# Normaliser of the linear attention in the eight-layer stack rewritten as a per-channel mean times one minus a reciprocal, with constant activation biases passed as immediates

A Trainium2 kernel in raw Bass, reviewed for correctness before it was run.

## The reference

~~~python
import numpy as np
import jax
import jax.numpy as jnp
def _softmax(x, axis=-1):
    return jax.nn.softmax(x, axis=axis)
def _gelu(x):
    return jax.nn.gelu(x, approximate=True)
def _silu(x):
    return jax.nn.silu(x)
def _sigmoid(x):
    return jax.nn.sigmoid(x)
def _layernorm(x, axis=-1, eps=1e-05):
    m = jnp.mean(x, axis=axis, keepdims=True)
    v = jnp.var(x, axis=axis, keepdims=True)
    return (x - m) / jnp.sqrt(v + eps)
def _scatter_add(tgt, idx, src, axis=0):
    return tgt.at[idx].add(src)
def _segment_sum(src, seg, n):
    return jax.ops.segment_sum(src, seg, n)
kernel_name = 'mk_adaln_d2_jaxref_r8_4b4669'
def setup_inputs(seed: int=0):
    np.random.seed(seed)
    _w = jnp.asarray
    def _L0_attn_setup():
        import jax, jax.numpy as jnp
        import numpy as np
        NUM_HEADS = 16
        VALUE_SIZE = 64
        MODEL_SIZE = 128
        BATCH = 4
        SEQ = 128
        key = jax.random.key(seed)
        ks = jax.random.split(key, 5)
        scale = 1.0 / np.sqrt(MODEL_SIZE)
        x = jax.random.normal(ks[0], (BATCH, SEQ, MODEL_SIZE), dtype=jnp.float32)
        w_q = jax.random.normal(ks[1], (MODEL_SIZE, NUM_HEADS * VALUE_SIZE), dtype=jnp.float32) * scale
        w_kv = jax.random.normal(ks[2], (MODEL_SIZE, NUM_HEADS * VALUE_SIZE), dtype=jnp.float32) * scale
        w_o = jax.random.normal(ks[3], (NUM_HEADS * VALUE_SIZE, MODEL_SIZE), dtype=jnp.float32) * scale
        k_weights = jax.random.normal(ks[4], (1, NUM_HEADS, 1, VALUE_SIZE), dtype=jnp.float32) * 0.02
        return {'x': x, 'w_q': w_q, 'w_kv': w_kv, 'w_o': w_o, 'k_weights': k_weights}
    _L0_attn_in = _L0_attn_setup()
    def _L0_ffn_setup():
        import jax, jax.numpy as jnp
        import numpy as np
        B, S, H, FF, E = (4, 512, 128, 512, 8)
        EPS = 1e-05
        key = jax.random.key(seed)
        ks = jax.random.split(key, 8)
        std = 0.02
        return {'x': jax.random.normal(ks[0], (B, S, H), jnp.float32), 'norm_weight': jnp.ones((H,), jnp.float32), 'router_w': jax.random.normal(ks[1], (E, H), jnp.float32) * std, 'router_b': jnp.zeros((E,), jnp.float32), 'fc1_w': jax.random.normal(ks[2], (E, FF, H), jnp.float32) * std, 'fc1_b': jnp.zeros((E, FF), jnp.float32), 'fc2_w': jax.random.normal(ks[3], (E, H, FF), jnp.float32) * std, 'fc2_b': jnp.zeros((E, H), jnp.float32)}
    _L0_ffn_in = _L0_ffn_setup()
    _L0_c = _w((lambda *s: np.random.randn(*s).astype(np.float32) * 0.05)(16, 128))
    _L0_wmod = _w((lambda *s: np.random.randn(*s).astype(np.float32) * 0.05)(128, 6 * 128) * 128 ** (-0.5))
    def _L1_attn_setup():
        import jax, jax.numpy as jnp
        import numpy as np
        B, H, D, K, F = (8, 16, 128, 64, 512)
        N, S = (4, 512)
        LN_EPS = 1e-06
        def _layer_norm(x, scale, bias):
            m = jnp.mean(x, axis=-1, keepdims=True)
            v = jnp.mean(jnp.square(x - m), axis=-1, keepdims=True)
            return (x - m) * jax.lax.rsqrt(v + LN_EPS) * scale + bias
        def _feature_map(x):
            return jax.nn.elu(x) + 1.0
        key = jax.random.key(seed)
        ks = jax.random.split(key, 9)
        w = lambda k, shape: jax.random.normal(k, shape, jnp.float32) * 0.02
        return {'x': jax.random.normal(ks[0], (N, S, D), jnp.float32), 'Wq': w(ks[1], (B, H, D, K)), 'bq': jnp.zeros((B, H, K), jnp.float32), 'Wk': w(ks[2], (B, H, D, K)), 'bk': jnp.zeros((B, H, K), jnp.float32), 'Wv': w(ks[3], (B, H, D, K)), 'bv': jnp.zeros((B, H, K), jnp.float32), 'Wo': w(ks[4], (B, H * K, D)), 'bo': jnp.zeros((B, D), jnp.float32), 'ln1_s': jnp.ones((B, D), jnp.float32), 'ln1_b': jnp.zeros((B, D), jnp.float32), 'W1': w(ks[5], (B, D, F)), 'b1': jnp.zeros((B, F), jnp.float32), 'W2': w(ks[6], (B, F, D)), 'b2': jnp.zeros((B, D), jnp.float32), 'ln2_s': jnp.ones((B, D), jnp.float32), 'ln2_b': jnp.zeros((B, D), jnp.float32)}
    _L1_attn_in = _L1_attn_setup()
    def _L1_ffn_setup():
        import jax, jax.numpy as jnp
        import numpy as np
        TOP_K = 2
        key = jax.random.key(seed)
        k1, k2, k3 = jax.random.split(key, 3)
        B, S, H, E = (4, 256, 128, 8)
        hidden_states = jax.random.normal(k1, (B, S, H), dtype=jnp.float32)
        Wg = jax.random.normal(k2, (H, E), dtype=jnp.float32) * H ** (-0.5)
        We = jax.random.normal(k3, (E, H, H), dtype=jnp.float32) * H ** (-0.5)
        be = jnp.zeros((E, H), dtype=jnp.float32)
        return {'hidden_states': hidden_states, 'Wg': Wg, 'We': We, 'be': be}
    _L1_ffn_in = _L1_ffn_setup()
    _L1_c = _w((lambda *s: np.random.randn(*s).astype(np.float32) * 0.05)(16, 128))
    _L1_wmod = _w((lambda *s: np.random.randn(*s).astype(np.float32) * 0.05)(128, 6 * 128) * 128 ** (-0.5))
    _d = {'L0_attn_x': _L0_attn_in['x'], 'L0_attn_w_q': _L0_attn_in['w_q'], 'L0_attn_w_kv': _L0_attn_in['w_kv'], 'L0_attn_w_o': _L0_attn_in['w_o'], 'L0_attn_k_weights': _L0_attn_in['k_weights'], 'L0_ffn_norm_weight': _L0_ffn_in['norm_weight'], 'L0_ffn_router_w': _L0_ffn_in['router_w'], 'L0_ffn_router_b': _L0_ffn_in['router_b'], 'L0_ffn_fc1_w': _L0_ffn_in['fc1_w'], 'L0_ffn_fc1_b': _L0_ffn_in['fc1_b'], 'L0_ffn_fc2_w': _L0_ffn_in['fc2_w'], 'L0_ffn_fc2_b': _L0_ffn_in['fc2_b'], 'L0_c': _L0_c, 'L0_wmod': _L0_wmod, 'L1_attn_Wq': _L1_attn_in['Wq'], 'L1_attn_bq': _L1_attn_in['bq'], 'L1_attn_Wk': _L1_attn_in['Wk'], 'L1_attn_bk': _L1_attn_in['bk'], 'L1_attn_Wv': _L1_attn_in['Wv'], 'L1_attn_bv': _L1_attn_in['bv'], 'L1_attn_Wo': _L1_attn_in['Wo'], 'L1_attn_bo': _L1_attn_in['bo'], 'L1_attn_ln1_s': _L1_attn_in['ln1_s'], 'L1_attn_ln1_b': _L1_attn_in['ln1_b'], 'L1_attn_W1': _L1_attn_in['W1'], 'L1_attn_b1': _L1_attn_in['b1'], 'L1_attn_W2': _L1_attn_in['W2'], 'L1_attn_b2': _L1_attn_in['b2'], 'L1_attn_ln2_s': _L1_attn_in['ln2_s'], 'L1_attn_ln2_b': _L1_attn_in['ln2_b'], 'L1_ffn_Wg': _L1_ffn_in['Wg'], 'L1_ffn_We': _L1_ffn_in['We'], 'L1_ffn_be': _L1_ffn_in['be'], 'L1_c': _L1_c, 'L1_wmod': _L1_wmod}
    _x0 = _d['L0_attn_x']
    _d['L0_attn_x'] = jax.random.normal(jax.random.fold_in(jax.random.key(seed), 1), (16, 256, 128), dtype=_x0.dtype)
    del _x0
    return _d
def reference(L0_attn_x, L0_attn_w_q, L0_attn_w_kv, L0_attn_w_o, L0_attn_k_weights, L0_ffn_norm_weight, L0_ffn_router_w, L0_ffn_router_b, L0_ffn_fc1_w, L0_ffn_fc1_b, L0_ffn_fc2_w, L0_ffn_fc2_b, L0_c, L0_wmod, L1_attn_Wq, L1_attn_bq, L1_attn_Wk, L1_attn_bk, L1_attn_Wv, L1_attn_bv, L1_attn_Wo, L1_attn_bo, L1_attn_ln1_s, L1_attn_ln1_b, L1_attn_W1, L1_attn_b1, L1_attn_W2, L1_attn_b2, L1_attn_ln2_s, L1_attn_ln2_b, L1_ffn_Wg, L1_ffn_We, L1_ffn_be, L1_c, L1_wmod):
    def _L0_attn_ref(x, w_q, w_kv, w_o, k_weights):
        import jax, jax.numpy as jnp
        import numpy as np
        NUM_HEADS = 16
        VALUE_SIZE = 64
        MODEL_SIZE = 128
        BATCH = 4
        SEQ = 128
        b, L, d = x.shape
        h, v = (NUM_HEADS, VALUE_SIZE)
        q = x @ w_q * (1.0 / jnp.sqrt(jnp.asarray(d, x.dtype)))
        q = q.reshape(b, L, h, v).transpose(0, 2, 1, 3)
        kv = (x @ w_kv).reshape(b, L, h, v).transpose(0, 2, 1, 3)
        k = kv * (1.0 + k_weights)
        logits = jnp.einsum('bhik,bhjk->bhij', q, k)
        mask = jnp.tril(jnp.ones((L, L), dtype=bool))
        logits = jnp.where(mask, logits, jnp.asarray(-1000000.0, logits.dtype))
        a = jax.nn.softmax(logits, axis=-1)
        y = jnp.einsum('bhij,bhjv->bhiv', a, kv)
        y = y.transpose(0, 2, 1, 3).reshape(b, L, h * v)
        return y @ w_o
    def _L0_ffn_ref(x, norm_weight, router_w, router_b, fc1_w, fc1_b, fc2_w, fc2_b):
        import jax, jax.numpy as jnp
        import numpy as np
        B, S, H, FF, E = (4, 512, 128, 512, 8)
        EPS = 1e-05
        b, s, h = x.shape
        T = b * s
        e = router_w.shape[0]
        cap = T // e
        x_flat = x.reshape(T, h)
        xn = x_flat * jax.lax.rsqrt(jnp.mean(x_flat * x_flat, axis=-1, keepdims=True) + EPS) * norm_weight
        logits = xn @ router_w.T + router_b
        probs = jax.nn.softmax(logits, axis=-1)
        gates, idx = jax.lax.top_k(probs.T, cap)
        xe = xn[idx]
        hmid = jnp.einsum('ech,efh->ecf', xe, fc1_w) + fc1_b[:, None, :]
        hmid = jax.nn.gelu(hmid, approximate=False)
        ye = jnp.einsum('ecf,ehf->ech', hmid, fc2_w) + fc2_b[:, None, :]
        flat_idx = idx.reshape(-1)
        weighted = (ye * gates[..., None]).reshape(-1, h)
        out = jnp.zeros((T, h), x.dtype).at[flat_idx].add(weighted)
        gate_sums = jnp.zeros((T, 1), x.dtype).at[flat_idx].add(gates.reshape(-1, 1))
        out = out / jnp.maximum(gate_sums, 1e-09)
        return out.reshape(b, s, h)
    def _L1_attn_ref(x, Wq, bq, Wk, bk, Wv, bv, Wo, bo, ln1_s, ln1_b, W1, b1, W2, b2, ln2_s, ln2_b):
        import jax, jax.numpy as jnp
        import numpy as np
        B, H, D, K, F = (8, 16, 128, 64, 512)
        N, S = (4, 512)
        LN_EPS = 1e-06
        def _layer_norm(x, scale, bias):
            m = jnp.mean(x, axis=-1, keepdims=True)
            v = jnp.mean(jnp.square(x - m), axis=-1, keepdims=True)
            return (x - m) * jax.lax.rsqrt(v + LN_EPS) * scale + bias
        def _feature_map(x):
            return jax.nn.elu(x) + 1.0
        n, s, _ = x.shape
        for i in range(B):
            residual = x
            Q = _feature_map(jnp.einsum('nsd,hdk->nshk', x, Wq[i]) + bq[i])
            Kf = _feature_map(jnp.einsum('nsd,hdk->nshk', x, Wk[i]) + bk[i])
            V = jnp.einsum('nsd,hdk->nshk', x, Wv[i]) + bv[i]
            KV = jnp.sum(Kf * V, axis=1)
            sumK = jnp.sum(Kf, axis=1)
            Z = 1.0 / (Q * sumK[:, None] + 1e-06)
            att = Q * KV[:, None] * Z
            att = att.reshape(n, s, H * K)
            y = jax.nn.gelu(att @ Wo[i] + bo[i])
            x = _layer_norm(y + residual, ln1_s[i], ln1_b[i])
            residual = x
            h = jax.nn.gelu(x @ W1[i] + b1[i])
            h = jax.nn.gelu(h @ W2[i] + b2[i])
            x = _layer_norm(h + residual, ln2_s[i], ln2_b[i])
        return x
    def _L1_ffn_ref(hidden_states, Wg, We, be):
        import jax, jax.numpy as jnp
        import numpy as np
        TOP_K = 2
        B, S, H = hidden_states.shape
        T = B * S
        x = hidden_states.reshape(T, H)
        probs = jax.nn.softmax(x @ Wg, axis=-1)
        top_vals, top_idx = jax.lax.top_k(probs, TOP_K)
        gates = top_vals / jnp.sum(top_vals, axis=-1, keepdims=True)
        expert_out = jnp.einsum('th,ehd->etd', x, We) + be[:, None, :]
        tok = jnp.arange(T)[:, None]
        sel = expert_out[top_idx, tok, :]
        out = jnp.sum(gates[..., None] * sel, axis=1)
        return out.reshape(B, S, H)
    x = L0_attn_x
    mod = (_silu(L0_c) @ L0_wmod).reshape(L0_c.shape[0], 6, 1, -1)
    sa, ca, ga, sb, cb, gb = (mod[:, 0], mod[:, 1], mod[:, 2], mod[:, 3], mod[:, 4], mod[:, 5])
    ga = (2 * (ga >= 0) - 1) * jnp.maximum(jnp.abs(ga), 0.25)
    gb = (2 * (gb >= 0) - 1) * jnp.maximum(jnp.abs(gb), 0.25)
    h = _layernorm(x, axis=-1) * (1 + ca) + sa
    x = x + ga * _L0_attn_ref(h, L0_attn_w_q, L0_attn_w_kv, L0_attn_w_o, L0_attn_k_weights)
    h = _layernorm(x, axis=-1) * (1 + cb) + sb
    x = x + gb * _L0_ffn_ref(h, L0_ffn_norm_weight, L0_ffn_router_w, L0_ffn_router_b, L0_ffn_fc1_w, L0_ffn_fc1_b, L0_ffn_fc2_w, L0_ffn_fc2_b)
    mod = (_silu(L1_c) @ L1_wmod).reshape(L1_c.shape[0], 6, 1, -1)
    sa, ca, ga, sb, cb, gb = (mod[:, 0], mod[:, 1], mod[:, 2], mod[:, 3], mod[:, 4], mod[:, 5])
    ga = (2 * (ga >= 0) - 1) * jnp.maximum(jnp.abs(ga), 0.25)
    gb = (2 * (gb >= 0) - 1) * jnp.maximum(jnp.abs(gb), 0.25)
    h = _layernorm(x, axis=-1) * (1 + ca) + sa
    x = x + ga * _L1_attn_ref(h, L1_attn_Wq, L1_attn_bq, L1_attn_Wk, L1_attn_bk, L1_attn_Wv, L1_attn_bv, L1_attn_Wo, L1_attn_bo, L1_attn_ln1_s, L1_attn_ln1_b, L1_attn_W1, L1_attn_b1, L1_attn_W2, L1_attn_b2, L1_attn_ln2_s, L1_attn_ln2_b)
    h = _layernorm(x, axis=-1) * (1 + cb) + sb
    x = x + gb * _L1_ffn_ref(h, L1_ffn_Wg, L1_ffn_We, L1_ffn_be)
    return x
_drawn_inputs = setup_inputs
def setup_inputs(seed=0):
    import zlib
    import numpy as np
    out = dict(_drawn_inputs(seed))
    spreads = {'L0_ffn_norm_weight': (1.0, 0.6),
     'L0_ffn_router_b': (0.0, 0.8),
     'L0_ffn_fc1_b': (0.0, 0.72),
     'L0_ffn_fc2_b': (0.0, 0.287),
     'L1_attn_bq': (0.0, 2.0),
     'L1_attn_bk': (0.0, 2.0),
     'L1_attn_bv': (0.0, 0.272),
     'L1_attn_bo': (0.0, 0.1),
     'L1_attn_ln1_s': (1.0, 0.2),
     'L1_attn_ln1_b': (0.0, 0.1),
     'L1_attn_b1': (0.0, 0.477),
     'L1_attn_b2': (0.0, 0.1),
     'L1_attn_ln2_s': (1.0, 0.2),
     'L1_attn_ln2_b': (0.0, 0.1),
     'L1_ffn_be': (0.0, 0.468)}
    factors = {'L0_attn_k_weights': 8.0,
     'L0_ffn_fc1_w': 3.565,
     'L0_ffn_fc2_w': 3.39,
     'L1_attn_Wq': 64.0,
     'L1_attn_Wk': 35.239}
    for name, (base, spread) in spreads.items():
        noise = np.random.default_rng([zlib.crc32(name.encode()), seed]).standard_normal(out[name].shape)
        drawn = base * np.exp(spread * noise) if base else spread * noise
        out[name] = jnp.asarray(drawn.astype(out[name].dtype))
    for name, factor in factors.items():
        out[name] = (out[name] * factor).astype(out[name].dtype)
    return out
~~~

## The kernel before

This version passed the check below.

Parts that the change does not touch are left out, as marked.

~~~python
from contextlib import ExitStack
import numpy as np
import concourse.bass as bass
from concourse import mybir
F32 = mybir.dt.float32
F32R = mybir.dt.float32r
BF16 = mybir.dt.bfloat16
I32 = mybir.dt.int32
U32 = mybir.dt.uint32
ALU = mybir.AluOpType
ACT = mybir.ActivationFunctionType
AX = mybir.AxisListType
P = 128
BATCH, SEQ, D = 16, 256, 128
TOKENS = BATCH * SEQ
TILES = TOKENS // P
HEADS, VAL = 16, 64
CH = HEADS * VAL
NC = CH // P
LAYERS = 8
FF = 512
NF = FF // P
EXPERTS = 8
CAP = TOKENS // EXPERTS
MASKED = -1.0e6
MOD_EPS = 1e-5
SA, CA, GA, SB, CB, GB = range(6)
# ... lines 28 to 50 left out
def setup_phase(nc, sem, d, g):
    with ExitStack() as ctx:
        sb = lambda n, s, t=F32: ctx.enter_context(nc.sbuf_tensor(n, s, t))
# ... lines 54 to 60 left out
        ct_ps = ctx.enter_context(nc.psum_tensor("ct_ps", [P, 2, BATCH], F32))
        mod_ps = ctx.enter_context(nc.psum_tensor("mod_ps", [P, 2, 6, BATCH], F32))
# ... lines 63 to 133 left out
def causal_attention_phase(nc, sem, d, g):
    with ExitStack() as ctx:
        sb = lambda n, s, t=F32: ctx.enter_context(nc.sbuf_tensor(n, s, t))
        ps = lambda n, s: ctx.enter_context(nc.psum_tensor(n, s, F32))
        QT = SEQ // P
# ... lines 139 to 175 left out
        PAIRS = HEADS // 2
# ... lines 177 to 477 left out
def router_phase(nc, sem, d, g):
    with ExitStack() as ctx:
        sb = lambda n, s, t=F32: ctx.enter_context(nc.sbuf_tensor(n, s, t))
        ps = lambda n, s: ctx.enter_context(nc.psum_tensor(n, s, F32))
        GT = 4
        TURNS = TILES // GT
# ... lines 484 to 530 left out
        def _(act):
            def modulate(n, s):
                act.wait_ge(c["x_turned"], n + 2)
                for k in range(2):
                    cols = slice(k * SEQ, (k + 1) * SEQ)
                    act.activation(h_t[:, s, cols], turned_x[s][:, cols], ACT.Identity, bias=g["mod"][:, 0, SB, bass.ds(2 * n + k, 1)],
                                   scale=g["mod"][:, 0, CB, bass.ds(2 * n + k, 1)]).then_inc(c["h_ready"], 1)
            def turn(n, s, more):
                if more:
# ... lines 540 to 598 left out
def select_phase(nc, sem, d, g):
    with ExitStack() as ctx:
        sb = lambda n, s, t=F32: ctx.enter_context(nc.sbuf_tensor(n, s, t))
        ps = lambda n, s: ctx.enter_context(nc.psum_tensor(n, s, F32))
        ET = [P, EXPERTS, TILES]
        QB = CAP // P
        VALS = 5
# ... lines 606 to 646 left out
        BITS = 30
# ... lines 648 to 652 left out
        def _(pool):
            pool.memset(ones[:], 1.0).then_inc(made, 1)
            pool.memset(before[:], 1.0).then_inc(made, 1)
            pool.memset(bit[:], 1 << (BITS - 1)).then_inc(made, 1)
            pool.memset(least[:], 0).then_inc(made, 1)
            pool.memset(zero[:], 0.0).then_inc(made, 1)
            pool.iota(column[:], pattern=[[1, P]], base=0, channel_multiplier=0, allow_small_or_imprecise_dtypes=True).then_inc(made, 1)
# ... lines 660 to 667 left out
        def _(act):
            act.wait_ge(sub_done, 1)
            act.activation(prob[:], shifted[:], ACT.Exp).then_inc(exp_done, 1)
        @block.vector
        def _(dve):
            by_tile = lambda t: t[:].rearrange("p e t -> p t e")
            flat = lambda t: t[:].rearrange("p e t -> p (e t)")
            over_tiles = lambda t: t.unsqueeze(2).broadcast_to(ET)
            dve.tensor_reduce(top[:], by_tile(prob), AX.X, ALU.max).then_inc(max_done, 1)
            dve.wait_ge(max_done, 1)
            dve.tensor_tensor(shifted[:], prob[:], top[:].unsqueeze(1).broadcast_to(ET), ALU.subtract).then_inc(sub_done, 1)
            dve.wait_ge(exp_done, 1)
            dve.tensor_reduce(total[:], by_tile(prob), AX.X, ALU.add).then_inc(sum_done, 1)
            dve.wait_ge(sum_done, 1)
            dve.reciprocal(top[:], total[:]).then_inc(inv_done, 1)
            dve.wait_ge(inv_done, 1)
            dve.tensor_tensor(prob[:], prob[:], top[:].unsqueeze(1).broadcast_to(ET), ALU.mult).then_inc(prob_done, 1)
            dve.wait_ge(prob_done, 1)
            dve.wait_ge(made, 8)
            with dve.Fori(0, BITS) as i:
                dve.wait_ge(c["least_ready"], i + 1)
                dve.wait_ge(c["bit_ready"], i + 1)
                dve.tensor_tensor(trial[:], least[:], bit[:], ALU.bitwise_or).then_inc(c["trial_ready"], 1)
                dve.wait_ge(c["trial_ready"], i + 2)
                dve.tensor_tensor(passed[:], prob[:], over_tiles(trial[:].bitcast(F32)), ALU.is_ge).then_inc(c["passed_ready"], 1)
# ... lines 693 to 697 left out
                dve.wait_ge(c["take_ready"], i + 2)
                dve.tensor_tensor(least[:], least[:], take[:], ALU.bitwise_or).then_inc(c["least_ready"], 1)
                dve.tensor_scalar(bit[:], bit[:], 1, None, ALU.logical_shift_right).then_inc(c["bit_ready"], 1)
            dve.wait_ge(c["least_ready"], BITS + 1)
# ... lines 702 to 731 left out
            dve.wait_ge(step, 14)
            dve.tensor_scalar(total[:], total[:], 1e-9, None, ALU.max).then_inc(step, 1)
            dve.wait_ge(step, 15)
            dve.reciprocal(g["inv_gates"][:], total[:]).then_inc(step, 1)
            dve.tensor_copy(part[0][:], prob[:]).then_inc(split_step, 1)
            dve.wait_ge(split_step, 1)
# ... lines 738 to 802 left out
def experts_phase(nc, sem, d, g):
    with ExitStack() as ctx:
        sb = lambda n, s, t=F32: ctx.enter_context(nc.sbuf_tensor(n, s, t))
        ps = lambda n, s: ctx.enter_context(nc.psum_tensor(n, s, F32))
        QB = CAP // P
# ... lines 808 to 834 left out
        def _(sp):
            sp.dma_start(bias[:, 0:CH], d["bk"]).then_inc(bias_in, 16)
            sp.dma_start(bias[:, CH:2 * CH], d["bq"]).then_inc(bias_in, 16)
            sp.dma_start(b1[:], d["fc1_b"]).then_inc(c["small_in"], 16)
            sp.dma_start(b2[:], d["fc2_b"].partition_broadcast(P)).then_inc(c["small_in"], 16)
# ... lines 840 to 845 left out
            for i in range(3):
                sp.dma_start(g["bias_dram"][:, i, :], part[i][:]).then_inc(parts_stored, 16)
            sp.wait_ge(c["zeroed"], 1)
            for q in range(4):
                sp.dma_start(g["sum_dram"].rearrange("(p t) d -> p t d", p=P)[:, 8 * q:8 * q + 8, :], zeros[:]).then_inc(c["cleared"], 16)
            sp.wait_ge(parts_stored, 48)
        @block.gpsimd
        def _(pool):
            pool.memset(zeros[:], 0.0).then_inc(c["zeroed"], 1)
            for e in range(EXPERTS):
                for b in range(QB):
# ... lines 857 to 869 left out
        def _(act):
# ... lines 871 to 878 left out
            for e in range(EXPERTS):
# ... lines 880 to 882 left out
                for j in range(NF):
                    act.wait_ge(c["h_filled"], NF * e + j + 1)
                    act.activation(hid[:, s, j, :], h_ps[j][:], ACT.Gelu, bias=b1[:, e, j:j + 1]).then_inc(c["h_ready"], 1)
        @block.vector
        def _(dve):
            dve.wait_ge(bias_in, 32)
            dve.tensor_scalar(bias[:], bias[:], 1.0, None, ALU.add).then_inc(split_step, 1)
            dve.wait_ge(split_step, 1)
            dve.tensor_copy(part[0][:], bias[:]).then_inc(split_step, 1)
            dve.wait_ge(split_step, 2)
            dve.tensor_tensor(rest[0][:], bias[:], part[0][:], ALU.subtract).then_inc(split_step, 1)
            dve.wait_ge(split_step, 3)
            dve.tensor_copy(part[1][:], rest[0][:]).then_inc(split_step, 1)
# ... lines 896 to 959 left out
def combine_phase(nc, sem, d, g):
    with ExitStack() as ctx:
        sb = lambda n, s, t=F32: ctx.enter_context(nc.sbuf_tensor(n, s, t))
        QX = BATCH // 4
# ... lines 964 to 967 left out
        gate = [ctx.enter_context(nc.psum_tensor(f"c_gate{i}", [P, 4, D], F32)) for i in range(QX)]
# ... lines 969 to 981 left out
        def _(act):
            for b in range(BATCH):
                act.activation(diag[:, b, :], g["ident"][:], ACT.Copy, scale=g["mod"][:, 0, GB, b:b + 1]).then_inc(diag_ready, 1)
        @block.vector
        def _(dve):
# ... lines 987 to 1002 left out
def stack_entry_phase(nc, sem, d, g):
    with ExitStack() as ctx:
        sb = lambda n, s, t=F32: ctx.enter_context(nc.sbuf_tensor(n, s, t))
        ps = lambda n, s: ctx.enter_context(nc.psum_tensor(n, s, F32))
        GT = 4
        TURNS = TILES // GT
# ... lines 1009 to 1031 left out
        def _(act):
            def modulate(n, s):
                act.wait_ge(c["x_turned"], n + 2)
                for k in range(2):
                    cols = slice(k * SEQ, (k + 1) * SEQ)
                    act.activation(h_t[:, s, cols], turned_x[s][:, cols], ACT.Identity, bias=g["mod"][:, 1, SA, bass.ds(2 * n + k, 1)],
                                   scale=g["mod"][:, 1, CA, bass.ds(2 * n + k, 1)]).then_inc(c["h_ready"], 1)
            def turn(n, s, more):
                if more:
# ... lines 1041 to 1077 left out
                pe.wait_ge(c["state_ready"], n + 1)
                for i in range(GT):
                    last = pe.transpose(turned_h[s][:, i, :], h_t[:, s, i * P:(i + 1) * P], g["ident"][:])
                last.then_inc(c["h_turned"], 1)
            pe.wait_ge(started, 1)
            turn_x(0, 0)
            paired_turns(pe, TURNS, turn)
def stack_phase(nc, sem, d, g):
    UNIT = 4 * P
    UNITS = LAYERS * (TOKENS // UNIT)
    PER = TOKENS // UNIT
    GROUPS = ((0, 3), (3, 6), (6, 8))
    LN_EPS, Z_EPS = 1e-6, 1e-6
    with ExitStack() as ctx:
        sb = lambda n, s, t=F32: ctx.enter_context(nc.sbuf_tensor(n, s, t))
        ps = lambda n, s: ctx.enter_context(nc.psum_tensor(n, s, F32))
        raw_qk = sb("t_raw_qk", [P, 2, CH])
        raw_v = sb("t_raw_v", [P, NC, D])
        raw_o = sb("t_raw_o", [P, NC, D])
        raw_1 = sb("t_raw_1", [P, FF])
        raw_2 = sb("t_raw_2", [P, NF, D])
        raw_ln = sb("t_raw_ln", [P, 2, D])
        raw_b3 = sb("t_raw_b3", [3, 2 * CH], BF16)
        wqk_hi = sb("t_wqk_hi", [P, 2, CH], F32R)
        wqk_lo = sb("t_wqk_lo", [P, 2, CH], F32R)
        wv = sb("t_wv", [P, NC, D])
        bv = sb("t_bv", [P, NC])
        bv_dot = sb("t_bv_dot", [P, NC])
        wo = sb("t_wo", [P, NC, D])
        w1_hi = sb("t_w1_hi", [P, FF], F32R)
        w1_lo = sb("t_w1_lo", [P, FF], F32R)
        w2 = sb("t_w2", [P, NF, D])
        b3 = sb("t_b3", [P, 2 * CH], BF16)
        ones_b = sb("t_ones_b", [P, 4 * P], BF16)
        ln_eps = sb("t_ln_eps", [P, 4])
        minus_one = sb("t_minus_one", [P, 1])
        z_eps = sb("t_z_eps", [P, 1])
        params = sb("t_params", [P, LAYERS, 10])
        bv_all = sb("t_bv_all", [P, LAYERS, NC])
        x_hi = sb("t_x_hi", [P, 2, UNIT], F32R)
        x_lo = sb("t_x_lo", [P, 2, UNIT], F32R)
        exp_k = sb("t_exp_k", [P, CH])
        exp_q = sb("t_exp_q", [P, 2 * UNIT])
        feat_k = sb("t_feat_k", [P, 4, CH])
        feat_q = sb("t_feat_q", [P, 2, NC, UNIT])
        kv = sb("t_kv", [P, 2, 2, NC])
        kv_b = sb("t_kv_b", [P, 2, NC])
        kv_out = sb("t_kv_out", [P, 2, 2, NC])
        sum_k = sb("t_sum_k", [P, 2, 2, NC])
        junk = sb("t_junk", [P, 3, D])
        recip = sb("t_recip", [P, 2, 2 * UNIT])
        y1 = sb("t_y1", [P, UNIT])
        x1 = sb("t_x1", [P, 2, UNIT])
        x1_hi = sb("t_x1_hi", [P, UNIT], F32R)
        x1_lo = sb("t_x1_lo", [P, UNIT], F32R)
        hid = sb("t_hid", [P, NF, UNIT])
        y2 = sb("t_y2", [P, UNIT])
        carrier = sb("t_carrier", [P, 4])
        pool_carrier = sb("t_pool_carrier", [P, 5])
        stats = sb("t_stats", [P, 2, 4, 6])
        moments = sb("t_moments", [P, 2, 4, 2])
        var_eps = sb("t_var_eps", [P, 2, 4, 1])
        rstd = sb("t_rstd", [P, 2, 4, 1])
        k_ps = ps("t_k_ps", [P, CH])
        q_ps = ps("t_q_ps", [P, 2 * UNIT])
        sum_ps = ps("t_sum_ps", [P, 512])
        o_ps = ps("t_o_ps", [P, UNIT])
        m0 = ps("t_m0", [P, UNIT])
        m1 = ps("t_m1", [P, UNIT])
        names = ("k_filled k_exp k_ready q_filled q_exp q_less_one q_ready sums_filled sums_drained kv_biased kv_ready "
                 "ln_ready recip_ready att_ready o_filled y1_ready z1_ready z1_turned bn1_done stats1_ready var1_ready rstd1_ready "
                 "n1_ready n1_turned x1_ready x1_hi_ready x1_split w1_filled hid_ready w2_filled y2_ready z2_ready z2_turned "
                 "bn2_done stats2_ready var2_ready rstd2_ready n2_ready n2_turned state_t_ready state_ready x_hi_ready x_split "
                 "wqk_hi_ready wqk_ready b3_ready bv_dot_ready wv_ready bv_ready wo_ready w1_hi_ready w1_ready w2_ready "
                 "raw_qk_in raw_v_in raw_o_in raw_1_in raw_2_in").split()
        c = {n: sem("t_" + n) for n in names}
        zeroed, const_in, free_seen = sem("t_zeroed"), sem("t_const_in"), sem("t_free_seen")
        block = ctx.enter_context(nc.Block())
        layer_of = lambda u: u >> 3
        place_of = lambda u: u & 7
        def run(eng, step):
            for t in range(4):
# ... lines 1160 to 1199 left out
        def _(pe):
            pe.wait_ge(zeroed, 3)
            ident = g["ident"][:]
            def keys(t, s, q):
                pe.wait_ge(c["k_ready"], 4 * t + q + 1)
                for half in range(2):
                    out, cols = k_ps[:, half * 512:(half + 1) * 512], slice(half * 512, (half + 1) * 512)
# ... lines 1207 to 1210 left out
                    last = pe.matmul(out, ones_b[:, 0:P], b3[:, cols], start=False, stop=True)
                last.then_inc(c["k_filled"], 1)
            def queries(t, s, q):
                pe.wait_ge(c["q_ready"], 4 * t + q + 1)
                for k in range(2):
                    out = q_ps[:, k * UNIT:(k + 1) * UNIT]
# ... lines 1217 to 1220 left out
                    last = pe.matmul(out, b3[:, CH + lo:CH + lo + P], ones_b[:], start=False, stop=True)
                last.then_inc(c["q_filled"], 1)
            def sums(t, n, k):
                if k == 0:
                    pe.wait_ge(c["k_ready"], 4 * t + 2 * n + 3)
                pe.wait_ge(c["sums_drained"], 6 * t + 3 * n + k + 1)
                for at, chunk in enumerate(range(*GROUPS[k])):
                    for i in range(2):
                        rows = g["state"][:, bass.ds(place_of(t) * 4 + 2 * n + i, 1), :]
                        last = pe.matmul(sum_ps[:, at * (D + 1):(at + 1) * (D + 1)], feat_k[:, 2 * n + i, chunk * P:(chunk + 1) * P],
                                         rows, start=(i == 0), stop=(i == 1))
                last.then_inc(c["sums_filled"], 1)
            def project(u, s, q):
                pe.wait_ge(c["att_ready"], 4 * u + q + 2)
# ... lines 1235 to 1241 left out
            def first_feed_forward(t, j):
# ... lines 1243 to 1246 left out
                else:
                    pe.wait_ge(c["hid_ready"], 4 * (t - 3) + max(j, 1))
                pe.matmul(bank[:], w1_hi[:, cols], x1_hi[:], start=True, stop=False)
                pe.matmul(bank[:], w1_hi[:, cols], x1_lo[:], start=False, stop=False)
# ... lines 1251 to 1324 left out
                        last = pe.transpose(m0[:, i * P:(i + 1) * P], y2[:, i * P:(i + 1) * P], ident)
                    last.then_inc(c["n2_turned"], 1)
                if B:
                    project(t - 1, 1 - s, 1)
                if A:
                    queries(t, s, 3)
                if B:
                    project(t - 1, 1 - s, 2)
            run(pe, step)
        @block.scalar
        def _(act):
            act.wait_ge(const_in, 32)
            act.wait_ge(zeroed, 7)
            def param(u, k):
                layer = layer_of(u)
                if not isinstance(layer, int):
                    layer = nc.s_assert_within(layer, 0, LAYERS - 1, skip_runtime_bounds_check_because="units end at 63")
                return params[:, bass.ds(layer, 1), k]
            def split_x(t, s):
                act.wait_ge(c["state_t_ready"], t + 2)
                act.activation(x_hi[:, s, :].unsqueeze(1), g["state_t"][:, bass.ds(place_of(t), 1), :], ACT.Copy).then_inc(c["x_hi_ready"], 1)
            def swap(layer, k):
                act.wait_ge(c["raw_qk_in"], 48 * layer + 49)
                act.activation(wqk_hi[:, k, :], raw_qk[:, k, :], ACT.Copy).then_inc(c["wqk_hi_ready"], 1)
            def exp_keys(t, q):
                act.wait_ge(c["k_filled"], 4 * t + q + 2)
                act.wait_ge(c["k_ready"], 4 * t + q + 1)
                act.activation(exp_k[:], k_ps[:], ACT.Exp, bias=minus_one[:, 0:1]).then_inc(c["k_exp"], 1)
            def exp_queries(t, q):
                act.wait_ge(c["q_filled"], 4 * t + q + 2)
                act.wait_ge(c["q_ready"], 4 * t + q + 1)
                act.activation(exp_q[:], q_ps[:], ACT.Exp, bias=minus_one[:, 0:1]).then_inc(c["q_exp"], 1)
            def log_z(u, s, q):
                if q == 0:
                    act.wait_ge(c["kv_ready"], u + 2)
                act.wait_ge(c["att_ready"], 4 * u + q)
                for k in range(2):
                    for n in range(2):
                        chunk, cols = 2 * q + k, slice(n * SEQ, (n + 1) * SEQ)
                        last = act.activation(recip[:, q % 2, k * UNIT + n * SEQ:k * UNIT + (n + 1) * SEQ],
                                              feat_q[:, s, chunk, cols], ACT.Ln, bias=z_eps[:, 0:1],
                                              scale=sum_k[:, s, n, chunk:chunk + 1])
                last.then_inc(c["ln_ready"], 1)
            def exp_z(u, q):
                act.wait_ge(c["ln_ready"], 4 * u + q + 2)
                act.activation(recip[:, q % 2, :], recip[:, q % 2, :], ACT.Exp, scale=-1.0).then_inc(c["recip_ready"], 1)
            def step(t, at, closing=None, opening=None):
                s = at % 2
                A, B, C, Dn, E = (active(at, k) for k in range(5))
                if at == 0:
                    act.preload_act_table_set("natural_log_exp_and_others")
                    swap(0, 0)
                    swap(0, 1)
                    split_x(0, 0)
# ... lines 1379 to 1386 left out
                if E:
                    if active(at, 5):
                        act.wait_ge(c["state_ready"], t - 5 + 2 + PER)
                    act.wait_ge(c["w2_filled"], t - 4 + 2)
                    act.activation(y2[:], m0[:], ACT.Gelu_apprx_tanh, bias=param(t - 4, 5)).then_inc(c["y2_ready"], 1)
                if C:
                    act.wait_ge(c["o_filled"], 4 * (t - 2) + 5)
                    act.activation(y1[:], o_ps[:], ACT.Gelu_apprx_tanh, bias=param(t - 2, 0)).then_inc(c["y1_ready"], 1)
                if Dn:
                    for j in range(NF):
                        act.wait_ge(c["w1_filled"], 4 * (t - 3) + j + 2)
                        act.activation(hid[:, j, :], (m1, m0)[j % 2][:], ACT.Gelu_apprx_tanh, bias=param(t - 3, 1 + j)).then_inc(c["hid_ready"], 1)
                if A or B:
                    act.preload_act_table_set("natural_log_exp_and_others")
# ... lines 1401 to 1413 left out
                if C:
                    act.wait_ge(c["n1_turned"], t - 2 + 2)
                    act.activation(x1[:, s, :], m1[:], ACT.Identity, bias=param(t - 2, 7), scale=param(t - 2, 6)).then_inc(c["x1_ready"], 1)
                if A:
                    exp_queries(t, 2)
# ... lines 1419 to 1425 left out
                if E:
                    act.wait_ge(c["n2_turned"], t - 4 + 2)
                    act.activation(g["state_t"][:, bass.ds(place_of(t - 4), 1), :], m0[:].unsqueeze(1), ACT.Identity,
                                   bias=param(t - 4, 9), scale=param(t - 4, 8)).then_inc(c["state_t_ready"], 1)
                if A:
                    exp_queries(t, 3)
                    if closing is not None:
                        swap(closing, 1)
            run(act, step)
        @block.vector
        def _(dve):
            dve.wait_ge(const_in, 32)
            dve.wait_ge(zeroed, 7)
            def swap(layer, k):
                cols = slice(k * CH, (k + 1) * CH)
                dve.wait_ge(c["raw_qk_in"], 48 * layer + 49)
                dve.tensor_copy(b3[0:3, cols], raw_b3[:, cols]).then_inc(c["b3_ready"], 1)
                dve.wait_ge(c["wqk_hi_ready"], 2 * layer + k + 2)
                dve.tensor_tensor(wqk_lo[:, k, :], raw_qk[:, k, :], wqk_hi[:, k, :].bitcast(F32), ALU.subtract).then_inc(c["wqk_ready"], 1)
            def swap_v(layer):
                dve.wait_ge(c["raw_v_in"], 32 * layer + 33)
                for k in range(NC):
                    dve.tensor_tensor_reduce(junk[:, 0, :], raw_v[:, k, :], raw_ln[:, 1, :], 1.0, 0.0, ALU.mult, ALU.add,
                                             bv_dot[:, k:k + 1]).then_inc(c["bv_dot_ready"], 1)
                    dve.wait_ge(c["bv_dot_ready"], NC * layer + k + 2)
                layer_bv = bv_all[:, bass.ds(layer, 1), :] if not isinstance(layer, int) else bv_all[:, layer:layer + 1, :]
                dve.tensor_tensor(bv[:].unsqueeze(1), bv_dot[:].unsqueeze(1), layer_bv, ALU.add).then_inc(c["bv_ready"], 1)
                dve.wait_ge(c["bv_ready"], layer + 2)
            def feature_k(t, q):
                dve.wait_ge(c["k_exp"], 4 * t + q + 2)
                dve.scalar_tensor_tensor(feat_k[:, q, :], exp_k[:], 1.0, k_ps[:], ALU.min, ALU.max).then_inc(c["k_ready"], 1)
            def feature_q(t, s, q):
                dve.wait_ge(c["q_exp"], 4 * t + q + 2)
                dve.tensor_scalar(exp_q[:], exp_q[:], 1.0, -1.0, ALU.min, ALU.add).then_inc(c["q_less_one"], 1)
                dve.wait_ge(c["q_less_one"], 4 * t + q + 2)
                dve.scalar_tensor_tensor(feat_q[:, s, 2 * q:2 * q + 2, :], exp_q[:].rearrange("p (k t) -> p k t", k=2), 1.0,
                                         q_ps[:].rearrange("p (k t) -> p k t", k=2), ALU.add, ALU.max).then_inc(c["q_ready"], 1)
            def attention(u, s, q):
                if q == 0:
                    dve.wait_ge(c["kv_ready"], u + 2)
                dve.wait_ge(c["recip_ready"], 4 * u + q + 2)
                for k in range(2):
                    for n in range(2):
                        chunk, cols = 2 * q + k, slice(n * SEQ, (n + 1) * SEQ)
                        a = feat_q[:, s, chunk, cols]
                        last = dve.scalar_tensor_tensor(a, a, kv_out[:, s, n, chunk:chunk + 1],
                                                        recip[:, q % 2, k * UNIT + n * SEQ:k * UNIT + (n + 1) * SEQ],
                                                        ALU.mult, ALU.mult)
                last.then_inc(c["att_ready"], 1)
            def sums(t, s, n, k):
                lo, hi = GROUPS[k]
                dve.wait_ge(c["sums_filled"], 6 * t + 3 * n + k + 2)
                dve.tensor_copy(sum_k[:, s, n, lo:hi].unsqueeze(2),
                                sum_ps[:, 0:(hi - lo) * (D + 1)].rearrange("p (k c) -> p k c", c=D + 1)[:, :, D:D + 1])
                for i, chunk in enumerate(range(lo, hi)):
                    last = dve.tensor_tensor_reduce(junk[:, i, :], sum_ps[:, i * (D + 1):i * (D + 1) + D], wv[:, chunk, :], 1.0, 0.0,
                                                    ALU.mult, ALU.add, kv[:, s, n, chunk:chunk + 1])
                last.then_inc(c["sums_drained"], 1)
            def layernorm_stats(u, j, bank, turned, bn_done, stats_ready):
                dve.wait_ge(turned, u + 2)
# ... lines 1486 to 1496 left out
            def step(t, at, closing=None, opening=None):
# ... lines 1498 to 1516 left out
                    feature_q(t, s, 0)
                if B:
                    sums(t - 1, 1 - s, 1, 1)
                if C:
                    layernorm_stats(t - 2, 0, m1, c["z1_turned"], c["bn1_done"], c["stats1_ready"])
                if E:
                    layernorm_stats(t - 4, 1, m0, c["z2_turned"], c["bn2_done"], c["stats2_ready"])
                if A:
                    feature_k(t, 1)
                if B:
                    sums(t - 1, 1 - s, 1, 2)
                    dve.wait_ge(c["sums_drained"], 6 * (t - 1) + 7)
                    dve.tensor_tensor(kv_b[:], sum_k[:, 1 - s, :, :], bv[:].unsqueeze(1).broadcast_to([P, 2, NC]), ALU.mult).then_inc(c["kv_biased"], 1)
                    dve.wait_ge(c["kv_biased"], t - 1 + 2)
                    dve.tensor_tensor(kv_out[:, 1 - s, :, :], kv[:, 1 - s, :, :], kv_b[:], ALU.add).then_inc(c["kv_ready"], 1)
                if opening is not None:
                    swap_v(opening)
                if A:
                    feature_q(t, s, 1)
                if C:
                    normalise(t - 2, 0, m1, y1, c["rstd1_ready"], c["n1_ready"])
                if A:
                    dve.wait_ge(c["wv_ready"], layer_of(t) + 2)
                    sums(t, s, 0, 0)
                if B:
                    attention(t - 1, 1 - s, 0)
                if A:
# ... lines 1544 to 1559 left out
                    feature_k(t, 3)
                    if closing is not None:
                        swap(closing, 0)
                    feature_q(t, s, 3)
                    if closing is not None:
                        swap(closing, 1)
            run(dve, step)
        @block.gpsimd
        def _(pool):
            pool.memset(ones_b[:], 1.0).then_inc(zeroed, 1)
            pool.memset(b3[:], 0.0).then_inc(zeroed, 1)
            pool.memset(ln_eps[:], LN_EPS).then_inc(zeroed, 1)
            pool.memset(minus_one[:], -1.0).then_inc(zeroed, 1)
            pool.memset(z_eps[:], Z_EPS).then_inc(zeroed, 1)
            pool.memset(carrier[:], 0.0).then_inc(zeroed, 1)
            pool.memset(pool_carrier[:], 0.0).then_inc(zeroed, 1)
            pool.wait_ge(zeroed, 7)
            def carry(k):
                pool.tensor_tensor(pool_carrier[:, k:k + 1], ln_eps[:, 0:1], ln_eps[:, 0:1], ALU.add)
            def copy(out, in_):
                return pool.tensor_scalar(out, in_, 1.0, 0.0, ALU.mult, ALU.add)
            def swap_wo(layer):
                pool.wait_ge(c["raw_o_in"], 16 * layer + 17)
                carry(0)
                copy(wo[:], raw_o[:]).then_inc(c["wo_ready"], 1)
            def swap_wv(layer):
                pool.wait_ge(c["raw_v_in"], 32 * layer + 33)
                pool.tensor_tensor(wv[:], raw_v[:], raw_ln[:, 0:1, :].broadcast_to([P, NC, D]), ALU.mult).then_inc(c["wv_ready"], 1)
            def swap_w1(layer):
                pool.wait_ge(c["raw_1_in"], 16 * layer + 17)
# ... lines 1590 to 1606 left out
            def step(t, at, opening=None):
# ... lines 1608 to 1612 left out
                if opening is not None:
                    pool.wait_ge(c["sums_drained"], 6 * (t - 1) + 7)
                    swap_wv(opening)
                if active(at, 0) and at != UNITS - 1:
# ... lines 1617 to 1649 left out
def stack_exit_phase(nc, sem, d, g):
    with ExitStack() as ctx:
        GT = 4
        TURNS = TILES // GT
        gated = ctx.enter_context(nc.sbuf_tensor("x_gated", [P, 2, GT * P], F32))
        turned = [ctx.enter_context(nc.psum_tensor(f"x_turned{i}", [P, GT, D], F32)) for i in range(2)]
# ... lines 1656 to 1682 left out
def top2_phase(nc, sem, d, g):
    with ExitStack() as ctx:
        sb = lambda n, s, t=F32: ctx.enter_context(nc.sbuf_tensor(n, s, t))
        ps = lambda n, s: ctx.enter_context(nc.psum_tensor(n, s, F32))
        GT = 4
        TURNS = TILES // GT
        ROW = [P, GT, EXPERTS]
# ... lines 1690 to 1734 left out
        STEPS = 17
# ... lines 1736 to 1746 left out
        def _(pool):
# ... lines 1748 to 1752 left out
            with pool.Fori(0, TURNS // 2) as m:
                for s in range(2):
                    n = 2 * m + s
                    x = g["x"][:, bass.ds(n * GT, GT), :]
                    for k in range(2):
# ... lines 1758 to 1761 left out
                        pool.wait_ge(c["added"], 2 * (2 * n + k) + 2)
                        pool.tensor_tensor(part, part, bias[:, s, 2 * k:2 * k + 2, :], ALU.add).then_inc(c["added"], 1)
                        pool.wait_ge(c["added"], 2 * (2 * n + k) + 3)
                        pool.tensor_tensor(part, part,
# ... lines 1766 to 1770 left out
        def _(act):
            act.wait_ge(w_in, 32)
            act.activation(w_hi[:], w_raw[:], ACT.Copy).then_inc(w_hi_ready, 1)
            for b in range(BATCH):
                act.activation(diag[:, b, :], g["ident"][:], ACT.Copy, scale=g["mod"][:, 1, GB, b:b + 1]).then_inc(diag_ready, 1)
            for q in range(BATCH // 4):
                act.wait_ge(gate_filled, q + 1)
                act.activation(gate_row[:, 4 * q:4 * q + 4, :], out_ps[q // 2][:, q % 2, :, :], ACT.Copy).then_inc(gate_copied, 1)
            def modulate(n, s):
                act.wait_ge(c["h_filled"], n + 2)
                for k in range(2):
                    cols = slice(k * SEQ, (k + 1) * SEQ)
                    act.activation(h[:, cols], h_ps[:, cols], ACT.Identity, bias=g["mod"][:, 1, SB, bass.ds(2 * n + k, 1)],
                                   scale=g["mod"][:, 1, CB, bass.ds(2 * n + k, 1)]).then_inc(c["h_ready"], 1)
                act.wait_ge(c["h_ready"], 2 * n + 3)
                act.activation(h_hi[:, s, :], h[:], ACT.Copy).then_inc(c["h_hi_ready"], 1)
            def turn(n, s, more):
                act.wait_ge(c["shifted"], n + 2)
                act.activation(exps[:], rest[:], ACT.Exp).then_inc(c["exp_ready"], 1)
                if more:
                    modulate(n + 1, 1 - s)
# ... lines 1792 to 1794 left out
                act.wait_ge(c["x_added"], n + 1)
                act.activation(bias[:, s, :, :], bias_ps[:], ACT.Copy).then_inc(c["bias_ready"], 1)
            modulate(0, 0)
            paired_turns(act, TURNS, turn)
        @block.vector
        def _(dve):
# ... lines 1801 to 1810 left out
            def gates(n):
# ... lines 1812 to 1814 left out
                dve.wait_ge(c["logits_filled"], n + 2)
                dve.tensor_reduce(top[:], logits_ps[:], AX.X, ALU.max).then_inc(c["gate_step"], 1)
                done(1)
                dve.tensor_tensor(rest[:], logits_ps[:], over(top), ALU.subtract).then_inc(c["shifted"], 1)
                dve.wait_ge(c["exp_ready"], n + 2)
                dve.tensor_reduce(first_val[:], exps[:], AX.X, ALU.max).then_inc(c["gate_step"], 1)
                done(2)
                dve.tensor_tensor(equal[:], exps[:], over(first_val), ALU.is_ge).then_inc(c["gate_step"], 1)
                done(3)
                dve.tensor_tensor(key[:], equal[:], ranks, ALU.mult).then_inc(c["gate_step"], 1)
                done(4)
                dve.tensor_reduce(last_key[:], key[:], AX.X, ALU.max).then_inc(c["gate_step"], 1)
                done(5)
                dve.tensor_tensor(first[:], key[:], over(last_key), ALU.is_ge).then_inc(c["gate_step"], 1)
                done(6)
                dve.scalar_tensor_tensor(rest[:], first[:], -2.0, exps[:], ALU.mult, ALU.add).then_inc(c["gate_step"], 1)
                done(7)
                dve.tensor_reduce(second_val[:], rest[:], AX.X, ALU.max).then_inc(c["gate_step"], 1)
                done(8)
                dve.tensor_tensor(equal[:], rest[:], over(second_val), ALU.is_ge).then_inc(c["gate_step"], 1)
                dve.tensor_tensor(gate_sum[:], first_val[:], second_val[:], ALU.add).then_inc(c["gate_step"], 1)
                done(10)
                dve.tensor_tensor(key[:], equal[:], ranks, ALU.mult).then_inc(c["gate_step"], 1)
                dve.reciprocal(top[:], gate_sum[:]).then_inc(c["gate_step"], 1)
                done(12)
                dve.tensor_reduce(last_key[:], key[:], AX.X, ALU.max).then_inc(c["gate_step"], 1)
                done(13)
                dve.tensor_tensor(second[:], key[:], over(last_key), ALU.is_ge).then_inc(c["gate_step"], 1)
# ... lines 1843 to 1935 left out
def fresh_semaphores(nc, phases):
    with ExitStack() as ctx:
        used = []
        def sem(name):
            used.append(ctx.enter_context(nc.semaphore(name)))
# ... lines 1941 to 1947 left out
def program(nc, d, out):
    with ExitStack() as ctx:
        sb = lambda n, s, t=F32: ctx.enter_context(nc.sbuf_tensor(n, s, t))
        g = {
# ... lines 1952 to 1960 left out
            "picked_in": [ctx.enter_context(nc.semaphore(f"e_picked_in{i}")) for i in range(EXPERTS)],
            "added": [ctx.enter_context(nc.semaphore(f"e_added{i}")) for i in range(EXPERTS)],
            "tokens_dram": nc.dram_tensor("tokens_dram", (TOKENS, D), F32, kind="Internal").ap(),
            "sum_dram": nc.dram_tensor("sum_dram", (TOKENS, D), F32, kind="Internal").ap(),
            "bias_dram": nc.dram_tensor("bias_dram", (LAYERS, 3, 2 * CH), BF16, kind="Internal").ap(),
        }
        def block0(sem):
            setup_phase(nc, sem, d, g)
            causal_attention_phase(nc, sem, d, g)
            with ExitStack() as ctx:
                local = lambda n, s, t=F32: ctx.enter_context(nc.sbuf_tensor(n, s, t))
# ... lines 1972 to 1979 left out
        def block1(sem):
            with ExitStack() as ctx:
                local = lambda n, s: ctx.enter_context(nc.sbuf_tensor(n, s, F32))
# ... lines 1983 to 2017 left out
def kernel(**inputs):
# ... lines 2019 to 2024 left out
    args = {n: nc.dram_tensor("in_" + n, a.shape, _mybir.dt.from_np(a.dtype), kind="ExternalInput").ap()
            for n, a in arrays.items()}
    out = nc.dram_tensor("out", (TILES, P, D), _mybir.dt.float32, kind="ExternalOutput").ap()
# ... lines 2028 to 2031 left out
~~~

## The change

The attention output q·KV/(q·sumK + eps) is rewritten as (1 − 1/(1 + q·sumK/eps))·KV/sumK. ScalarE takes Ln with scale sumK/eps and bias 1, then Exp of the negative. VectorE finishes with one single-tensor `tensor_scalar`, using a precomputed column `neg_mean`, in place of a two-tensor operation. ScalarE can start as soon as `z_scale` exists, under a new semaphore `scale_ready`, and the constant bias tiles `minus_one` and `z_eps` give way to immediates.

~~~diff
--- before.py
+++ after.py
@@ -1086,9 +1086,9 @@
     UNIT = 4 * P
     UNITS = LAYERS * (TOKENS // UNIT)
     PER = TOKENS // UNIT
     GROUPS = ((0, 3), (3, 6), (6, 8))
-    LN_EPS, Z_EPS = 1e-6, 1e-6
+    LN_EPS, Z_EPS, LEAST_SUM = 1e-6, 1e-6, 1e-30
     with ExitStack() as ctx:
         sb = lambda n, s, t=F32: ctx.enter_context(nc.sbuf_tensor(n, s, t))
         ps = lambda n, s: ctx.enter_context(nc.psum_tensor(n, s, F32))
         raw_qk = sb("t_raw_qk", [P, 2, CH])
@@ -1109,10 +1109,8 @@
         w2 = sb("t_w2", [P, NF, D])
         b3 = sb("t_b3", [P, 2 * CH], BF16)
         ones_b = sb("t_ones_b", [P, 4 * P], BF16)
         ln_eps = sb("t_ln_eps", [P, 4])
-        minus_one = sb("t_minus_one", [P, 1])
-        z_eps = sb("t_z_eps", [P, 1])
         params = sb("t_params", [P, LAYERS, 10])
         bv_all = sb("t_bv_all", [P, LAYERS, NC])
         x_hi = sb("t_x_hi", [P, 2, UNIT], F32R)
         x_lo = sb("t_x_lo", [P, 2, UNIT], F32R)
@@ -1121,9 +1119,13 @@
         feat_k = sb("t_feat_k", [P, 4, CH])
         feat_q = sb("t_feat_q", [P, 2, NC, UNIT])
         kv = sb("t_kv", [P, 2, 2, NC])
         kv_b = sb("t_kv_b", [P, 2, NC])
-        kv_out = sb("t_kv_out", [P, 2, 2, NC])
+        kv_all = sb("t_kv_all", [P, 2, NC])
+        z_scale = sb("t_z_scale", [P, 2, 2, NC])
+        least = sb("t_least", [P, 2, NC])
+        inv_sum = sb("t_inv_sum", [P, 2, NC])
+        neg_mean = sb("t_neg_mean", [P, 2, 2, NC])
         sum_k = sb("t_sum_k", [P, 2, 2, NC])
         junk = sb("t_junk", [P, 3, D])
         recip = sb("t_recip", [P, 2, 2 * UNIT])
         y1 = sb("t_y1", [P, UNIT])
@@ -1143,9 +1145,9 @@
         sum_ps = ps("t_sum_ps", [P, 512])
         o_ps = ps("t_o_ps", [P, UNIT])
         m0 = ps("t_m0", [P, UNIT])
         m1 = ps("t_m1", [P, UNIT])
-        names = ("k_filled k_exp k_ready q_filled q_exp q_less_one q_ready sums_filled sums_drained kv_biased kv_ready "
+        names = ("k_filled k_exp k_ready q_filled q_exp q_less_one q_ready sums_filled sums_drained kv_biased scale_ready kv_ready "
                  "ln_ready recip_ready att_ready o_filled y1_ready z1_ready z1_turned bn1_done stats1_ready var1_ready rstd1_ready "
                  "n1_ready n1_turned x1_ready x1_hi_ready x1_split w1_filled hid_ready w2_filled y2_ready z2_ready z2_turned "
                  "bn2_done stats2_ready var2_ready rstd2_ready n2_ready n2_turned state_t_ready state_ready x_hi_ready x_split "
                  "wqk_hi_ready wqk_ready b3_ready bv_dot_ready wv_ready bv_ready wo_ready w1_hi_ready w1_ready w2_ready "
@@ -1333,9 +1335,9 @@
             run(pe, step)
         @block.scalar
         def _(act):
             act.wait_ge(const_in, 32)
-            act.wait_ge(zeroed, 7)
+            act.wait_ge(zeroed, 5)
             def param(u, k):
                 layer = layer_of(u)
                 if not isinstance(layer, int):
                     layer = nc.s_assert_within(layer, 0, LAYERS - 1, skip_runtime_bounds_check_because="units end at 63")
@@ -1348,23 +1350,23 @@
                 act.activation(wqk_hi[:, k, :], raw_qk[:, k, :], ACT.Copy).then_inc(c["wqk_hi_ready"], 1)
             def exp_keys(t, q):
                 act.wait_ge(c["k_filled"], 4 * t + q + 2)
                 act.wait_ge(c["k_ready"], 4 * t + q + 1)
-                act.activation(exp_k[:], k_ps[:], ACT.Exp, bias=minus_one[:, 0:1]).then_inc(c["k_exp"], 1)
+                act.activation(exp_k[:], k_ps[:], ACT.Exp, bias=-1.0).then_inc(c["k_exp"], 1)
             def exp_queries(t, q):
                 act.wait_ge(c["q_filled"], 4 * t + q + 2)
                 act.wait_ge(c["q_ready"], 4 * t + q + 1)
-                act.activation(exp_q[:], q_ps[:], ACT.Exp, bias=minus_one[:, 0:1]).then_inc(c["q_exp"], 1)
+                act.activation(exp_q[:], q_ps[:], ACT.Exp, bias=-1.0).then_inc(c["q_exp"], 1)
             def log_z(u, s, q):
                 if q == 0:
-                    act.wait_ge(c["kv_ready"], u + 2)
+                    act.wait_ge(c["scale_ready"], u + 2)
                 act.wait_ge(c["att_ready"], 4 * u + q)
                 for k in range(2):
                     for n in range(2):
                         chunk, cols = 2 * q + k, slice(n * SEQ, (n + 1) * SEQ)
                         last = act.activation(recip[:, q % 2, k * UNIT + n * SEQ:k * UNIT + (n + 1) * SEQ],
-                                              feat_q[:, s, chunk, cols], ACT.Ln, bias=z_eps[:, 0:1],
-                                              scale=sum_k[:, s, n, chunk:chunk + 1])
+                                              feat_q[:, s, chunk, cols], ACT.Ln, bias=1.0,
+                                              scale=z_scale[:, s, n, chunk:chunk + 1])
                 last.then_inc(c["ln_ready"], 1)
             def exp_z(u, q):
                 act.wait_ge(c["ln_ready"], 4 * u + q + 2)
                 act.activation(recip[:, q % 2, :], recip[:, q % 2, :], ACT.Exp, scale=-1.0).then_inc(c["recip_ready"], 1)
@@ -1434,9 +1436,9 @@
             run(act, step)
         @block.vector
         def _(dve):
             dve.wait_ge(const_in, 32)
-            dve.wait_ge(zeroed, 7)
+            dve.wait_ge(zeroed, 5)
             def swap(layer, k):
                 cols = slice(k * CH, (k + 1) * CH)
                 dve.wait_ge(c["raw_qk_in"], 48 * layer + 49)
                 dve.tensor_copy(b3[0:3, cols], raw_b3[:, cols]).then_inc(c["b3_ready"], 1)
@@ -1466,12 +1468,10 @@
                 dve.wait_ge(c["recip_ready"], 4 * u + q + 2)
                 for k in range(2):
                     for n in range(2):
                         chunk, cols = 2 * q + k, slice(n * SEQ, (n + 1) * SEQ)
-                        a = feat_q[:, s, chunk, cols]
-                        last = dve.scalar_tensor_tensor(a, a, kv_out[:, s, n, chunk:chunk + 1],
-                                                        recip[:, q % 2, k * UNIT + n * SEQ:k * UNIT + (n + 1) * SEQ],
-                                                        ALU.mult, ALU.mult)
+                        last = dve.tensor_scalar(feat_q[:, s, chunk, cols], recip[:, q % 2, k * UNIT + n * SEQ:k * UNIT + (n + 1) * SEQ],
+                                                 -1.0, neg_mean[:, s, n, chunk:chunk + 1], ALU.add, ALU.mult)
                 last.then_inc(c["att_ready"], 1)
             def sums(t, s, n, k):
                 lo, hi = GROUPS[k]
                 dve.wait_ge(c["sums_filled"], 6 * t + 3 * n + k + 2)
@@ -1525,11 +1525,16 @@
                     feature_k(t, 1)
                 if B:
                     sums(t - 1, 1 - s, 1, 2)
                     dve.wait_ge(c["sums_drained"], 6 * (t - 1) + 7)
+                    dve.tensor_scalar(z_scale[:, 1 - s, :, :], sum_k[:, 1 - s, :, :], 1.0 / Z_EPS, None, ALU.mult).then_inc(c["scale_ready"], 1)
                     dve.tensor_tensor(kv_b[:], sum_k[:, 1 - s, :, :], bv[:].unsqueeze(1).broadcast_to([P, 2, NC]), ALU.mult).then_inc(c["kv_biased"], 1)
-                    dve.wait_ge(c["kv_biased"], t - 1 + 2)
-                    dve.tensor_tensor(kv_out[:, 1 - s, :, :], kv[:, 1 - s, :, :], kv_b[:], ALU.add).then_inc(c["kv_ready"], 1)
+                    dve.tensor_scalar(least[:], sum_k[:, 1 - s, :, :], LEAST_SUM, None, ALU.max).then_inc(c["kv_biased"], 1)
+                    dve.wait_ge(c["kv_biased"], 4 * (t - 1) + 3)
+                    dve.tensor_tensor(kv_all[:], kv[:, 1 - s, :, :], kv_b[:], ALU.add).then_inc(c["kv_biased"], 1)
+                    dve.reciprocal(inv_sum[:], least[:]).then_inc(c["kv_biased"], 1)
+                    dve.wait_ge(c["kv_biased"], 4 * (t - 1) + 5)
+                    dve.scalar_tensor_tensor(neg_mean[:, 1 - s, :, :], kv_all[:], -1.0, inv_sum[:], ALU.mult, ALU.mult).then_inc(c["kv_ready"], 1)
                 if opening is not None:
                     swap_v(opening)
                 if A:
                     feature_q(t, s, 1)
@@ -1568,13 +1573,11 @@
         def _(pool):
             pool.memset(ones_b[:], 1.0).then_inc(zeroed, 1)
             pool.memset(b3[:], 0.0).then_inc(zeroed, 1)
             pool.memset(ln_eps[:], LN_EPS).then_inc(zeroed, 1)
-            pool.memset(minus_one[:], -1.0).then_inc(zeroed, 1)
-            pool.memset(z_eps[:], Z_EPS).then_inc(zeroed, 1)
             pool.memset(carrier[:], 0.0).then_inc(zeroed, 1)
             pool.memset(pool_carrier[:], 0.0).then_inc(zeroed, 1)
-            pool.wait_ge(zeroed, 7)
+            pool.wait_ge(zeroed, 5)
             def carry(k):
                 pool.tensor_tensor(pool_carrier[:, k:k + 1], ln_eps[:, 0:1], ln_eps[:, 0:1], ALU.add)
             def copy(out, in_):
                 return pool.tensor_scalar(out, in_, 1.0, 0.0, ALU.mult, ALU.add)
~~~

## The check

The check is the build for the chip, then a run in the instruction-level simulator with its race detector on. The run must end, and the outputs must be finite and agree with the reference within bounds. The ways it can end:

A. it passes
B. a data race: two accesses to the same memory (SBUF, PSUM or DRAM) that nothing orders, a PSUM bank conflict among them
C. a semaphore race: a wait that different increments can meet, or an increment or clear that is not ordered with a wait and can change what the wait sees
D. deadlock or hang: instructions wait on each other for ever, whether the build finds the cycle, the simulator stops, or the run times out
E. NaN or inf turns up in an output or on the way
F. wrong values: finite, but they differ from the reference by more than the check allows
G. a read of memory that was never written or still holds another tile's data, or an access out of bounds
H. the build refuses the kernel: no space, an operand or instruction that the hardware rules do not allow, or a check of the builder such as low-precision accumulation
I. the chip stops the program with an error

## The review, before the run

**Algebra.** `recip` becomes eps/(eps + q·sumK). `tensor_scalar(..., -1.0, neg_mean, ALU.add, ALU.mult)` gives (recip − 1)·(−KV/sumK), which equals q·KV/(q·sumK + eps). The operand order matches existing `tensor_scalar` and `scalar_tensor_tensor` calls.

**Numerics.**
- `feat_q` is never negative, because min(e^q, 1) − 1 + 1 ≥ 0, so the Ln argument is at least 1.
- The upper end is roughly 75 · 1e4 · 1e6 ≈ 7.5e11, with a logarithm near 27, and nothing overflows.
- At q = 0 the chain gives Ln(1) = 0, Exp(0) = 1 and output 0, as the reference does.
- Near recip = 1 the subtraction costs about 6e-8 of the channel mean, which is harmless in absolute terms.
- A vanishing `sum_k` is held by `LEAST_SUM`. KV shrinks with it, so KV · 1e30 stays finite.

**`kv_biased` counts.** `kv_biased` starts at 1, as its existing `t - 1 + 2` wait shows. Each unit u = t − 1 now adds four.
- After `kv_b` and `least` the value is 1 + 4u + 2, matching `4 * (t - 1) + 3`.
- After `kv_all` and `inv_sum` it is 4u + 5, matching the second wait.
- All four increments of a unit come from VectorE in order, and no other engine waits on this semaphore.

**`z_scale`.**
- VectorE writes it after `dve.wait_ge(c["sums_drained"], 6 * (t - 1) + 7)`, so all six sum groups are in.
- ScalarE reads it after `act.wait_ge(c["scale_ready"], u + 2)`, which is 1 + (u + 1).
- A slot is rewritten two units later. By then VectorE has passed `recip_ready` for that unit's last quarter, which follows `ln_ready`, so every Ln read is done.

**`feat_q`.** The Ln read used to be ordered by `kv_ready` and now by `scale_ready`. The `z_scale` instruction also follows `feature_q(u, s, 3)` on VectorE, and the kernel already relies on in-order completion there (`last.then_inc`). The attention overwrite still waits for `recip_ready`, hence for Ln.

**Single-buffered temporaries.**
- `kv_b` and `least` have their reads finished at the 4u + 5 wait.
- `kv_all` and `inv_sum` are read by the `neg_mean` instruction. `attention` waits for its `kv_ready` before the next unit rewrites them.
- `neg_mean` is a pointer scalar covered by the same wait, and it keeps the two slots `kv_out` had.
- `sum_k` is now read on VectorE only.

**Start-up.** Five memsets remain and the shown waits became 5. `pe.wait_ge(zeroed, 3)` still covers `ones_b` and `b3`, which stay among the first three.

**Deadlock.** `scale_ready` is raised earlier in the same VectorE sequence that raises `kv_ready`, so no new cycle appears.

**Space.** New columns add 448 bytes per partition and old ones free 136. Stack tensors come to about 159 KB, plus about 49 KB for `state`, `state_t` and `x`, and about 1.3 KB for `ident` and `mod`. That is near 209.5 KB against about 213 KB usable by the Trainium skill's SBUF page. It is tight, but growth is only about 312 bytes. One more semaphore is small against the 256 on the core, of which some are reserved.

**Least trusted place.** `bias=-1.0` and `bias=1.0` on Exp and Ln are the doubtful lines. Every other non-default bias shown is an SBUF column, so the kernel itself does not prove that the builder takes a nonzero float. The Trainium skill's page on ScalarE activation tables says bias and scale may be immediates or per-partition pointers, and the ScalarE page times the immediate form. `exp_z` already uses an immediate scale. Ln mixes a pointer scale with an immediate bias, and neither page forbids that.

Chances: A 0.82, B 0.03, C 0.01, D 0.02, E 0.01, F 0.03, G 0.01, H 0.06, I 0.01.

Forecast: A

## The result

The version passed the check. It also gave the right result on a Trainium2 chip.

## Why

The result settles the outcome. The reasons below are read from the printed code. No run with a part left out is shown, so every "would have" is not run.

**Arithmetic.** With r = eps/(eps + q·sumK), the attention line computes (r − 1)·(−KV/sumK). That equals q·KV/(q·sumK + eps), the reference's value. The Ln argument is 1 plus a non-negative number, because `feature_q` builds min(e, 1) − 1 and then takes the maximum of that plus 1 and the second input. `feature_k` keeps the key features at 0 or above in the same way, and `sum_k` is read as their sum; the column of `state` it comes from is filled in lines left out. Keeping `bias=z_eps` beside the rescaled `z_scale`, or losing the −1.0 in `neg_mean`, would have given wrong values.

**`kv_biased`.** The old wait, `t - 1 + 2` after one increment per unit, implies a start value of 1. The block now raises it four times per unit.
- For u = t − 1, two raises give 4u + 3, the first wait: `4 * (t - 1) + 3`.
- Two more give 4u + 5, the second wait.
- Had the first wait kept the old stride of one per unit, as u + 3, it would have been met too early from the second unit on. `kv_all` and `inv_sum` could then have started without a wait that holds them behind `kv_b` and `least`.

**`z_scale`.** VectorE writes it after `dve.wait_ge(c["sums_drained"], 6 * (t - 1) + 7)`, which is 1 + 6(u + 1). ScalarE reads it after `act.wait_ge(c["scale_ready"], u + 2)`. It has two slots. A slot comes round again two units later, after `attention` has waited on `recip_ready`. `exp_z` raises that only after its own wait on `ln_ready`, so the Ln reads are over.

**`feat_q` read earlier.** `log_z` no longer waits for `kv_ready`. While a next unit is active, its `feature_q(t, s, 0)` precedes the `z_scale` line on VectorE and waits on `q_exp`. ScalarE raises `q_exp` only after `q_ready` has reached 4t + 1, and 4t + 1 = 4u + 5 counts all four quarters of unit u. For the last unit, A is off and that chain is absent. There the order rests on VectorE finishing `feature_q(u, s, 3)` before the later instruction that raises `scale_ready`. The old code rested on the same order through `kv_ready`.

**`feat_q` overwritten.** `attention` now only writes it, and it still waits for `recip_ready`, hence for the Ln reads.

**`neg_mean`.** It is a per-partition scalar written and read on VectorE. The retained `dve.wait_ge(c["kv_ready"], u + 2)` covers that pair. The ScalarE wait moved to `scale_ready`; moving this one too would have left that read with no wait on the instruction that writes the column.

**`recip`.** `att_ready` at `4 * u + q` means quarters up to q − 2 of unit u have finished, which is the last reader of slot `q % 2`.

**Start-up.** Two memsets and two increments of `zeroed` are gone, and the three waits for 7 became 5. Any wait left at 7 would have hung. TensorE's wait for 3 still covers `ones_b` and `b3`.

**Immediates.** The build took `bias=-1.0` and `bias=1.0`, the latter beside a pointer scale.

**Not settled.** The margin left in SBUF depends partly on allocations in lines left out. The size of the numerical error is not shown, only that it stayed within bounds. Whether the change saves time is not shown.

## On a chip

A simulator pass leaves open whether a per-partition scalar is really visible to the next VectorE instruction. This rests on the Trainium skill's page on VectorE perf modes, which reports stale reads of a just-written scalar operand when no semaphore stands between, and here the wait on `kv_ready` stands between. Here the chip run gave the right result, so it did no harm in that run.

## The review in hindsight

The forecast was right. The deciding steps were the `kv_biased` count, 4u + 3 and 4u + 5 against a start of 1, and the check that `attention` keeps its own wait on `kv_ready` while ScalarE moves to `scale_ready`.

One argument was thinner than the code allowed. For the earlier read of `feat_q` the review said "the kernel already relies on in-order completion there". While a next unit is active there is a semaphore chain: `feature_q(t, s, 0)` waits on `q_exp`, which ScalarE raises after `q_ready` reaches 4t + 1. Only the last unit needs the in-order argument, and the review did not separate the two cases.

The place it trusted least, the immediate biases, proved harmless. Its doubt was fair, since no other line shown passed a nonzero float as a bias.

## What to carry to other kernels

When a consumer is moved to an earlier semaphore, list every buffer the old semaphore ordered for it, not only the operand that the new one announces, and find the chain for each, the last trip of a pipeline included. When one semaphore gets more increments per trip, recompute the stride of every wait on it from its start value. When initialisers are removed, recount every wait on their shared count: a wait for all of them must come down, while one that covers earlier initialisers that remain, as TensorE's wait for 3 does here, need not. A per-partition scalar written and read on the same engine still needs a wait that covers the write, or an explicit drain, between the two.
